# A change to a kernel

A Trainium2 kernel in Tile for eight cores. Each change is traced through the code before it is run; then its result is given, and at the end why.

## The inputs

From the reference program:

~~~python
kernel_name = 'mk_vit_tower_cls_d1_tok_img1024_r4_31c033'
~~~

The reference program's inputs, by name, type and shape, before any split over the cores:

~~~text
x: bfloat16 [64, 3, 96, 96]
cls_tok: bfloat16 [1, 1, 256]
L0_tok_W: bfloat16 [256, 768]
L0_tok_b: bfloat16 [256]
L0_tok_pos_embd: bfloat16 [1, 36, 256]
L0_attn_Wq: bfloat16 [256, 256]
L0_attn_Wk: bfloat16 [256, 256]
L0_attn_Wv: bfloat16 [256, 256]
L0_attn_Wo: bfloat16 [256, 256]
L0_ffn_gate_w: bfloat16 [16, 256]
L0_ffn_gate_bias: bfloat16 [16]
L0_ffn_w1: bfloat16 [16, 128, 256]
L0_ffn_w2: bfloat16 [16, 256, 128]
L0_ffn_w3: bfloat16 [16, 128, 256]
L0_ffn_ws1: bfloat16 [128, 256]
L0_ffn_ws2: bfloat16 [256, 128]
L0_ffn_ws3: bfloat16 [128, 256]
~~~

## The kernel

This version passes the check below.

~~~python
from contextlib import ExitStack
from concourse import bass, mybir
from concourse.replica_groups import get_cc_xor_peer_info
BF = mybir.dt.bfloat16
F32 = mybir.dt.float32
ALU = mybir.AluOpType
ACTF = mybir.ActivationFunctionType
AX = mybir.AxisListType
ET = mybir.EngineType
TILES = [(0, 3), (3, 3), (6, 2)]
BIG = 1.0e30
def input_shard_spec():
    e = ("core_a", "core_b", "hbm")
    return {
        "x": (e, None, None, None),
        "L0_ffn_w1": (e, None, None),
        "L0_ffn_w2": (e, None, None),
        "L0_ffn_w3": (e, None, None),
    }
def kernel(tc, ins, outs):
    nc = tc.nc
    ins = {k: v[tuple(slice(None) for _ in v.shape)] for k, v in ins.items()}
    out = outs[0][:, :, :]
    x = ins["x"]
    PE, V, S, G = nc.tensor, nc.vector, nc.scalar, nc.gpsimd
    with ExitStack() as ctx:
        const = ctx.enter_context(tc.tile_pool(name="const", bufs=1))
        work = ctx.enter_context(tc.tile_pool(name="work", bufs=2))
        small = ctx.enter_context(tc.tile_pool(name="small", bufs=6))
        hpool = ctx.enter_context(tc.tile_pool(name="hp", bufs=17))
        dpool = ctx.enter_context(tc.tile_pool(name="dram", bufs=1, space=bass.MemoryType.DRAM))
        psh = ctx.enter_context(tc.psum_pool(name="psh", bufs=1))
        psb = ctx.enter_context(tc.psum_pool(name="psb", bufs=1))
        turns, order = [0], [0, 1, 2, 3, 4]
        def ps(shape, dt=F32, bank=None):
            if bank is None:
                bank = order[turns[0] % 5]
                turns[0] += 1
            return psb.tile(shape, dt, name=f"b{bank}", tag=f"b{bank}")
        def f32(t):
            names = "abcde"[:len(t.shape) - 1]
            return t.rearrange(f"p {' '.join(names)} -> p ({' '.join(names)})").bitcast(F32)
        xs = const.tile([96, 3, 768], BF, name="xs")
        xv = x.rearrange("b c h w -> (b c h w)").rearrange("(j p f) -> p j f", j=3, p=96)
        for j in range(3):
            nc.sync.dma_start(out=xs[:, j, :], in_=xv[:, j, :])
        W_sb = const.tile([128, 2, 768], BF, name="W_sb")
        Wt_ = ins["L0_tok_W"].rearrange("(a p) d -> p a d", p=128)
        for a in range(2):
            nc.sync.dma_start(out=W_sb[:, a], in_=Wt_[:, a])
        w13 = const.tile([128, 2, 2, 256], BF, name="w13")
        w2n = const.tile([128, 2, 2, 128], BF, name="w2n")
        nc.sync.dma_start(out=w13[:, 0], in_=ins["L0_ffn_w1"].rearrange("e i d -> i e d"))
        nc.sync.dma_start(out=w13[:, 1], in_=ins["L0_ffn_w3"].rearrange("e i d -> i e d"))
        nc.sync.dma_start(out=w2n[:], in_=ins["L0_ffn_w2"].rearrange("e (a p) i -> p e a i", p=128))
        wz = const.tile([128, 256], BF, name="wz")
        V.memset(wz[:], 0.0)
        zt = const.tile([128, 1], F32, name="zt")
        V.memset(zt[:], 0.0)
        posb = const.tile([128, 256], BF, name="posb")
        V.memset(posb[:], 0.0)
        nc.sync.dma_start(out=posb[0:1, :], in_=ins["cls_tok"][0])
        nc.sync.dma_start(out=posb[1:37, :], in_=ins["L0_tok_pos_embd"][0])
        nc.sync.dma_start(out=posb[37:38, :], in_=ins["L0_tok_b"].unsqueeze(0))
        Wq = const.tile([128, 2, 256], BF, name="Wq")
        Wk = const.tile([128, 2, 256], BF, name="Wk")
        Wv = const.tile([128, 2, 256], BF, name="Wv")
        Wo = const.tile([128, 2, 256], BF, name="Wo")
        for t, n in ((Wk, "Wk"), (Wq, "Wq"), (Wv, "Wv"), (Wo, "Wo")):
            nc.sync.dma_start(out=t[:], in_=ins["L0_attn_" + n].rearrange("(a p) d -> p a d", p=128))
        gw = const.tile([16, 256], BF, name="gw")
        nc.sync.dma_start(out=gw[:], in_=ins["L0_ffn_gate_w"])
        gbias = const.tile([128, 16], BF, name="gbias")
        nc.sync.dma_start(out=gbias[:], in_=ins["L0_ffn_gate_bias"].partition_broadcast(128))
        ws13 = const.tile([128, 2, 256], BF, name="ws13")
        ws2 = const.tile([128, 2, 128], BF, name="ws2")
        nc.sync.dma_start(out=ws13[:, 0], in_=ins["L0_ffn_ws1"])
        nc.sync.dma_start(out=ws13[:, 1], in_=ins["L0_ffn_ws3"])
        nc.sync.dma_start(out=ws2[:], in_=ins["L0_ffn_ws2"].rearrange("(a p) i -> p a i", p=128))
        ident = const.tile([128, 128], BF, name="ident")
        G.memset(f32(ident[:]), 0.0)
        G.affine_select(out=ident[:], in_=ident[:], compare_op=ALU.not_equal, fill=1.0,
                        base=0, pattern=[[-1, 128]], channel_multiplier=1)
        nident = const.tile([128, 128], BF, name="nident")
        G.memset(f32(nident[:]), 0.0)
        G.affine_select(out=nident[:], in_=nident[:], compare_op=ALU.not_equal, fill=-1.0,
                        base=0, pattern=[[-1, 128]], channel_multiplier=1)
        sel_t = const.tile([128, 296], BF, name="sel")
        G.memset(sel_t[:].bitcast(F32), 0.0)
        sel = sel_t[:].rearrange("p (b n) -> p b n", n=37)
        G.affine_select(out=sel, in_=sel, compare_op=ALU.not_equal, fill=1.0,
                        base=-37, pattern=[[0, 8], [0, 37]], channel_multiplier=1)
        G.memset(sel[:, :, 0:1], 0.0)
        for r in (0, 64):
            G.affine_select(out=sel, in_=sel, compare_op=ALU.not_equal, fill=1.0,
                            base=-r, pattern=[[0, 8], [-1, 37]], channel_multiplier=1)
        patchT = const.tile([128, 6, 8, 37], BF, name="patchT")
        G.memset(patchT[:, :, :, 0:1], 0.0)
        mhalf = const.tile([128, 1], F32, name="mhalf")
        G.memset(mhalf[:], -0.5)
        hm = const.tile([128, 8], F32, name="hm")
        G.memset(hm[:], 1.0)
        G.affine_select(out=hm[:], in_=hm[:], compare_op=ALU.is_ge, fill=0.0,
                        base=0, pattern=[[-16, 8]], channel_multiplier=1)
        G.affine_select(out=hm[:], in_=hm[:], compare_op=ALU.is_ge, fill=0.0,
                        base=15, pattern=[[16, 8]], channel_multiplier=-1)
        hm4 = const.tile([128, 4], F32, name="hm4")
        G.tensor_tensor(out=hm4[:], in0=hm[:, 0:4], in1=hm[:, 4:8], op=ALU.add)
        cmask = const.tile([128, 37], BF, name="cmask")
        G.memset(cmask[:], 0.0)
        for r in (0, 64):
            G.affine_select(out=cmask[r:r + 64], in_=cmask[r:r + 64], compare_op=ALU.is_ge, fill=-BIG,
                            base=0, pattern=[[-1, 37]], channel_multiplier=1)
        pexp = []
        for T in range(3):
            t = const.tile([111, 18, 37], BF, name=f"pexp{T}")
            G.memset(t[:, 16:18, :], 0.0)
            pexp.append(t)
        qz = const.tile([128, 2, 8 * 148], BF, name="qz")
        V.memset(qz[:], 0.0)
        ptz = [const.tile([111, 6, 462], BF, name=f"ptz{T}") for T in range(3)]
        for T in range(2):
            S.copy(out=f32(ptz[T][:]), in_=zt[:111].broadcast_to([111, 1386]))
        vexp_t = const.tile([111, 8 * 306], BF, name="vexp")
        vexp = vexp_t[:].rearrange("p (b r g d) -> p b r g d", b=8, r=3, g=6)
        vsb = const.tile([111, 3, 3, 6, 17], BF, name="vsb")
        vdram = dpool.tile([296, 3, 6, 17], BF, name="vdram")
        gb05 = const.tile([128, 16], F32, name="gb05")
        gs8 = const.tile([128, 3, 8], F32, name="gs8")
        ob = const.tile([128, 3, 256], BF, name="ob")
        oall = const.tile([128, 3, 7, 256], BF, name="oall")
        G.memset(f32(ptz[2][:]), 0.0)
        G.memset(vexp_t[:].bitcast(F32), 0.0)
        G.memset(vsb[:, :, :, 5, 0:16], 0.0)
        G.memset(vsb[:, :, :, :, 16], 1.0)
        G.memset(gs8[:], -BIG)
        def filler(n, rhs, K, bank=None):
            if n:
                fill = ps([128, 256], F32, bank)
                for _ in range(n):
                    PE.matmul(fill[:], lhsT=wz[:K, 0:128], rhs=rhs, start=True, stop=True, skip_group_check=True)
        filler(14, wz[:], 128)
        xsv = xs[:].rearrange("p j (ph wp pw) -> p j wp ph pw", ph=8, wp=6)
        xg = const.tile([96, 3, 6, 8, 16], BF, name="xg")
        for j in range(3):
            V.tensor_copy(out=xg[:, j], in_=xsv[:, j])
        pT4 = patchT[:].rearrange("p (c u) b n -> p c u b n", u=2)
        pTf = patchT[:].rearrange("p k b n -> p k (b n)")
        sel_f = sel_t[:]
        WT = const.tile([128, 6, 2, 128], BF, name="WT")
        WTf = WT[:].rearrange("p k a e -> p k (a e)")
        wmine = const.tile([128, 2, 6, 128], BF, name="wmine")
        h_ps = []
        with tc.manual_schedule(engines={ET.PE}):
            for wp in range(6):
                p = ps([128, 8, 3, 6, 2], BF)
                pf = p[:].rearrange("p b c h u -> p (b c h u)")
                for j in range(3):
                    PE.transpose(pf[:, j * 96:(j + 1) * 96],
                                 xg[:, j, wp].rearrange("p a b -> p (a b)"), ident[0:96, 0:96])
                for u in range(2):
                    dst = pT4[:, :, u, :, 1 + wp:37:6]
                    src = p[:, :, :, :, u].rearrange("p b c h -> p c b h")
                    if u == 0 and wp % 3 < 2:
                        V.tensor_copy(out=dst, in_=src)
                    else:
                        S.copy(out=dst, in_=src)
            for k0 in (0, 3):
                p = psh.tile([128, 3, 2, 128], BF, name=f"w{k0}", tag=f"h{k0 // 3}")
                for k in range(3):
                    for a in range(2):
                        PE.transpose(p[:, k, a, :], W_sb[:, a, (k0 + k) * 128:(k0 + k + 1) * 128], ident[:])
                V.tensor_copy(out=WT[:, k0:k0 + 3], in_=p[:])
            for e in range(2):
                if e == 0:
                    p = psh.tile([128, 6, 128], BF, name="wm", tag="h2")
                else:
                    p = ps([128, 6, 128], BF)
                for m in range(2):
                    for a in range(2):
                        PE.transpose(p[:, 2 * m + a], w13[:, m, e, a * 128:(a + 1) * 128], ident[:])
                for a in range(2):
                    PE.transpose(p[:, 4 + a], w2n[:, e, a, :], ident[:])
                S.copy(out=wmine[:, e], in_=p[:])
            for T in range(3):
                h_ps.append(psh.tile([128, 256], F32, name=f"h{T}", tag=f"h{T}"))
            for T, (b0, ni) in enumerate(TILES):
                P, t0 = ni * 37, b0 * 37
                for k in range(6):
                    PE.matmul(h_ps[T][:P, :], lhsT=pTf[:, k, t0:t0 + P], rhs=WTf[:, k, :], start=(k == 0), stop=False)
                PE.matmul(h_ps[T][:P, :], lhsT=sel_f[:, t0:t0 + P], rhs=posb[:], start=False, stop=True)
            filler(8, WT[:, 0].rearrange("p a e -> p (a e)"), 128)
        walls = [const.tile([128, 8, 768], BF, name=f"wall{e}") for e in range(2)]
        def broadcast(e):
            with tc.collective(replica_groups=[list(range(8))], shared_outs=[walls[e][:]], sems=1) as cc:
                inc = cc.remote_dma_broadcast_einops(walls[e][:], wmine[:, e].rearrange("p s i -> p (s i)"),
                                                     remote_sem=cc.sems[0], repeat="R p f -> S p R f")
                cc.wait_inc(cc.sems[0], inc, acquire=[walls[e][:]])
        broadcast(0)
        xnT = const.tile([128, 2, 296], BF, name="xnT")
        x2T = const.tile([128, 2, 296], BF, name="x2T")
        kT = const.tile([128, 2, 296], BF, name="kT")
        kexp = const.tile([128, 2, 4, 296], BF, name="kexp")
        gT = const.tile([128, 2, 16], BF, name="gT")
        sts, mvs, rss, nbs, xns = {}, {}, {}, {}, {}
        sps, mxs, qps, os_, rcs, ons, oTs = {}, {}, {}, {}, {}, {}, {}
        def span(T):
            b0, ni = TILES[T]
            return b0, ni, ni * 37, b0 * 37
        def stats(T):
            stats_a(T)
            stats_b(T)
        def stats_a(T):
            P = span(T)[2]
            st = small.tile([128, 6], F32, name="st")
            V.bn_stats(out=st[:P], in_=h_ps[T][:P, :])
            sts[T] = st
        def stats_b(T):
            stats_c(T)
            stats_d(T)
        def stats_c(T):
            P, st = span(T)[2], sts[T]
            mv = small.tile([128, 2], F32, name="mv")
            V.bn_aggr(out=mv[:P], in_=st[:P])
            mvs[T] = mv
        def stats_d(T):
            P, mv = span(T)[2], mvs[T]
            rs = small.tile([128, 1], F32, name="rs")
            V.tensor_scalar(out=mv[:P, 1:2], in0=mv[:P, 1:2], scalar1=1e-5, scalar2=None, op0=ALU.add)
            G.tensor_tensor(out=rs[:P], in0=mv[:P, 1:2], in1=mhalf[:P], op=ALU.pow)
            rss[T] = rs
        def negmean(T):
            P = span(T)[2]
            nb = small.tile([128, 1], F32, name="nb")
            V.tensor_scalar(out=nb[:P], in0=mvs[T][:P, 0:1], scalar1=rss[T][:P], scalar2=-1.0, op0=ALU.mult, op1=ALU.mult)
            nbs[T] = nb
        def norm(T, act=False):
            P = span(T)[2]
            xn = work.tile([128, 256], BF, name="xn", bufs=3)
            if act:
                S.activation(out=xn[:P], in_=h_ps[T][:P, :], func=ACTF.Identity, scale=rss[T][:P], bias=nbs[T][:P])
            else:
                V.tensor_scalar(out=xn[:P], in0=h_ps[T][:P, :], scalar1=mvs[T][:P, 0:1], scalar2=rss[T][:P],
                                op0=ALU.subtract, op1=ALU.mult)
            xns[T] = xn
        def turn(T, dst, copy, bank):
            P, t0 = span(T)[2:]
            p = ps([128, 2, 112], BF, bank)
            for a in range(2):
                PE.transpose(p[:, a, :P], xns[T][:P, a * 128:(a + 1) * 128], ident[:P, :P])
            copy(out=dst[:, :, t0:t0 + P], in_=p[:, :, :P])
        def values(T, bank, copy):
            b0, ni, P, t0 = span(T)
            p = ps([128, 256], F32, bank)
            for a in range(2):
                PE.matmul(p[:P], lhsT=xnT[:, a, t0:t0 + P], rhs=Wv[:, a, :], start=(a == 0), stop=(a == 1))
            copy(out=vsb[:P, T, :, 0:5, 0:16], in_=p[:P, 0:240].rearrange("p (g r d) -> p r g d", r=3, d=16))
            copy(out=vsb[:P, T, 0, 5, 0:16], in_=p[:P, 240:256])
            nc.sync.dma_start(out=vdram[t0:t0 + P], in_=vsb[:P, T])
        def spread_values(lo, hi):
            for r in range(3):
                nc.sync.dma_start(out=vexp[r * 37:(r + 1) * 37, lo:hi, r].rearrange("k b g d -> k b (g d)"),
                                  in_=vdram[lo * 37:hi * 37, r].rearrange("(b k) g d -> k b (g d)", k=37))
        def projection(W, c, bank):
            p = ps([128, 296], F32, bank)
            for a in range(2):
                PE.matmul(p[:], lhsT=W[:, a, c * 128:(c + 1) * 128], rhs=xnT[:, a, :], start=(a == 0), stop=(a == 1))
            return p
        def mask_keys(c, ms):
            for m in ms:
                V.tensor_scalar(out=kexp[:, c, m, :], in0=kT[:, c, :], scalar1=hm4[:, m:m + 1], scalar2=None, op0=ALU.mult)
        def spread_queries(c):
            S.mul(out=qz[:, c].rearrange("p (b s) -> p b s", s=148)[:, :, :37],
                  in_=qps[c][:].rearrange("p (b t) -> p b t", t=37), mul=0.25)
        def scores(T, j, bank):
            b0, ni, P, t0 = span(T)
            s = ps([111, 2, 4, 37], F32, bank)
            PE.matmul(s[:P].rearrange("p c m k -> p (c m k)"), lhsT=sel_t[64 * j:64 * j + 64, t0:t0 + P],
                      rhs=cmask[64 * j:64 * j + 64].unsqueeze(1).broadcast_to([64, 8, 37]), start=True, stop=True)
            sps[T, j] = s
        def scores_of(T, j, c):
            b0, ni, P, t0 = span(T)
            for i in range(ni):
                b = b0 + i
                PE.matmul(sps[T, j][:P, c].rearrange("p m k -> p (m k)"),
                          lhsT=qz[64 * j:64 * j + 64, c, b * 148 - 37 * i:b * 148 - 37 * i + P],
                          rhs=kexp[64 * j:64 * j + 64, c, :, b * 37:(b + 1) * 37],
                          start=False, stop=True, skip_group_check=True)
        def maxima(T, j):
            P = span(T)[2]
            mx = small.tile([111, 8], BF, name="mx")
            V.tensor_reduce(out=mx[:P], in_=sps[T, j][:P].rearrange("p c m k -> p (c m) k"), axis=AX.X, op=ALU.max)
            mxs[T, j] = mx
        def shift(T, j):
            P = span(T)[2]
            PE.matmul(sps[T, j][:P].rearrange("p c m k -> p (c m k)"), lhsT=nident[:P, :P],
                      rhs=mxs[T, j][:P].unsqueeze(2).broadcast_to([P, 8, 37]), start=False, stop=True, skip_group_check=True)
        def exps(T, j):
            P = span(T)[2]
            S.activation(out=pexp[T][:P, 0:16].rearrange("p (c j m) k -> p c j m k", j=2, m=4)[:, :, j],
                         in_=sps[T, j][:P], func=ACTF.Exp)
        def probsT(T, bank, copies):
            P, ni = span(T)[2], span(T)[1]
            pef = pexp[T][:].rearrange("p h k -> p (h k)")
            pt = ps([111, 6, 112], BF, bank)
            for g in range(6):
                PE.transpose(pt[:, g, :P], pef[:P, g * 111:g * 111 + 111], ident[:P, :P])
            dst = ptz[T][:, :, :148 * ni].rearrange("p g (i s) -> p g i s", s=148)[:, :, :, :37]
            src = pt[:, :, 0:P].rearrange("p g (i t) -> p g i t", t=37)
            n = 6 // len(copies)
            for j, copy in enumerate(copies):
                copy(out=dst[:, j * n:(j + 1) * n], in_=src[:, j * n:(j + 1) * n])
        def attend(T, bank):
            b0, ni, P, t0 = span(T)
            o = ps([128, 18, 17], F32, bank)
            of = o[:].rearrange("p h d -> p (h d)")
            for g in range(6):
                for i in range(ni):
                    PE.matmul(of[:, g * 51:g * 51 + 51], lhsT=ptz[T][:, g, i * 111:i * 111 + 128],
                              rhs=vexp[:, b0 + i, :, g, :],
                              start=(i == 0), stop=(i == ni - 1))
            os_[T] = o
        def recip(T):
            P, o = span(T)[2], os_[T]
            rc = small.tile([111, 16], F32, name="rc")
            V.reciprocal(out=rc[:P], in_=o[:P, 0:16, 16])
            rcs[T] = rc
        def scale(T):
            P, o, rc = span(T)[2], os_[T], rcs[T]
            on = work.tile([111, 16, 16], BF, name="on", bufs=3)
            V.tensor_tensor(out=on[:P], in0=o[:P, 0:16, 0:16], in1=rc[:P].unsqueeze(2).broadcast_to([P, 16, 16]), op=ALU.mult)
            ons[T] = on
        def oturn(T, copy, bank):
            P = span(T)[2]
            onf = ons[T][:].rearrange("p h d -> p (h d)")
            p = ps([128, 2, 112], BF, bank)
            for a in range(2):
                PE.transpose(p[:, a, :P], onf[:P, a * 128:(a + 1) * 128], ident[:P, :P])
            oT = work.tile([128, 2, 111], BF, name="oT", bufs=3)
            copy(out=oT[:, :, :P], in_=p[:, :, :P])
            oTs[T] = oT
        def project(T):
            P = span(T)[2]
            for a in range(2):
                PE.matmul(h_ps[T][:P, :], lhsT=oTs[T][:, a, :P], rhs=Wo[:, a, :], start=False, stop=(a == 1), skip_group_check=True)
        wsT = const.tile([128, 6, 128], BF, name="wsT")
        def shared_weights(bank):
            p = ps([128, 6, 128], BF, bank)
            for s_ in range(6):
                m, a = divmod(s_, 2)
                PE.transpose(p[:, s_], ws13[:, m, a * 128:(a + 1) * 128] if m < 2 else ws2[:, a, :], ident[:])
            return p
        def gate_logits(T):
            P, t0 = span(T)[2:]
            for a in range(2):
                PE.matmul(lg[:P, T, :], lhsT=x2T[:, a, t0:t0 + P], rhs=gT[:, a, :], start=(a == 0), stop=(a == 1))
        Vc, Sc = V.tensor_copy, S.copy
        with tc.manual_schedule(engines={ET.PE, ET.Activation, ET.DVE, ET.Pool}):
            stats(0)
            stats(1)
            negmean(0)
            stats(2)
            norm(0, act=True)
            norm(1)
            turn(0, xnT, Sc, 0)
            G.tensor_scalar(out=gb05[:], in0=gbias[:], scalar1=0.5, scalar2=None, op0=ALU.add)
            filler(2, xns[0][:111, :], 111, 3)
            norm(2)
            turn(1, xnT, Sc, 1)
            values(0, 4, Vc)
            turn(2, xnT, Sc, 2)
            values(1, 3, Sc)
            kp = [projection(Wk, 0, 0)]
            S.copy(out=kT[:, 0, :], in_=kp[0][:])
            mask_keys(0, (0, 1, 2, 3))
            kp.append(projection(Wk, 1, 1))
            S.copy(out=kT[:, 1, :], in_=kp[1][:])
            mask_keys(1, (0, 1, 2))
            qps[0] = projection(Wq, 0, 2)
            spread_queries(0)
            S.activation(out=kexp[:, 1, 3, :], in_=kp[1][:], func=ACTF.Copy, scale=hm4[:, 3:4])
            qps[1] = projection(Wq, 1, 3)
            spread_queries(1)
            values(2, 4, Sc)
            spread_values(0, 6)
            spread_values(6, 8)
            scores(0, 0, 0)
            scores(0, 1, 2)
            scores_of(0, 0, 0)
            scores_of(0, 1, 0)
            scores(1, 0, 1)
            scores(1, 1, 3)
            scores_of(0, 0, 1)
            maxima(0, 0)
            scores_of(0, 1, 1)
            maxima(0, 1)
            for j in range(2):
                scores_of(1, j, 0)
                scores_of(1, j, 1)
                maxima(1, j)
            for j in range(2):
                shift(0, j)
                exps(0, j)
            for j in range(2):
                scores(2, j, (4, 0)[j])
                scores_of(2, j, 0)
                scores_of(2, j, 1)
                maxima(2, j)
            gate0 = small.tile([111, 1], BF, name="gate0")
            G.tensor_copy(out=gate0[:74], in_=mxs[2, 1][:74, 0:1])
            broadcast(1)
            for j in range(2):
                shift(1, j)
                exps(1, j)
            probsT(0, 2, (Vc,))
            for j in range(2):
                shift(2, j)
                exps(2, j)
            probsT(1, 1, (Vc,))
            tl = const.tile([1, 1], F32, name="tl")
            S.activation(out=tl[:], in_=pexp[2][0:1, 15, 0:1], func=ACTF.Silu)
            attend(0, 3)
            recip(0)
            probsT(2, 0, (Vc,))
            attend(1, 4)
            scale(0)
            recip(1)
            p = ps([128, 2, 16], BF, 3)
            for a in range(2):
                PE.transpose(p[:, a], gw[:, a * 128:(a + 1) * 128], ident[:16, :16])
            S.copy(out=gT[:], in_=p[:])
            attend(2, 2)
            scale(1)
            recip(2)
            oturn(0, Sc, 1)
            scale(2)
            oturn(1, Sc, 0)
            project(0)
            oturn(2, Sc, 3)
            stats_a(0)
            project(1)
            stats_a(1)
            mv2 = small.tile([128, 2, 2], F32, name="mv2")
            rs2 = small.tile([128, 2], F32, name="rs2")
            for T in range(2):
                V.bn_aggr(out=mv2[:111, T], in_=sts[T][:111])
                mvs[T], rss[T] = mv2[:, T], rs2[:, T:T + 1]
            V.tensor_scalar(out=mv2[:111, :, 1], in0=mv2[:111, :, 1], scalar1=1e-5, scalar2=None, op0=ALU.add)
            G.tensor_tensor(out=rs2[:111], in0=mv2[:111, :, 1], in1=mhalf[:111].broadcast_to([111, 2]), op=ALU.pow)
            project(2)
            stats_a(2)
            stats_c(2)
            stats_d(2)
            negmean(0)
            p = shared_weights(4)
            norm(0, act=True)
            lg = ps([128, 3, 16], F32, 0)
            V.memset(lg[64:128], 0.0)
            norm(1)
            filler(11, ons[2][:].rearrange("p h d -> p (h d)")[:74], 74, 1)
            turn(0, x2T, Sc, 2)
            norm(2)
            turn(1, x2T, Sc, 3)
            turn(2, x2T, Vc, 1)
            gate_logits(0)
            gate_logits(1)
            gate_logits(2)
            V.tensor_copy(out=wsT[:, 0:3], in_=p[:, 0:3])
            V.tensor_copy(out=wsT[:, 3:6], in_=p[:, 3:6])
            N = 111
            th = const.tile([128, 3, 16], F32, name="th")
            S.activation(out=th[:N], in_=lg[:N], func=ACTF.Tanh, scale=0.5)
            sb = const.tile([128, 3, 4, 4], F32, name="sb")
            sbf = sb[:].rearrange("p t g e -> p t (g e)")
            V.scalar_tensor_tensor(out=sbf[:N], in0=th[:N], scalar=0.5, in1=gb05[:N].unsqueeze(1).broadcast_to([N, 3, 16]),
                                   op0=ALU.mult, op1=ALU.add)
            V.tensor_reduce(out=gs8[:N, :, 0:4], in_=sb[:N], axis=AX.X, op=ALU.max)
            m8 = const.tile([128, 3, 8], F32, name="m8")
            for T in range(3):
                V.max(out=m8[:N, T, :], in_=gs8[:N, T, :])
            V.memset(m8[:N, :, 2:8], -2 * BIG)
            gr = const.tile([128, 3, 8], F32, name="gr")
            for T in range(3):
                V.match_replace(out=gr[:N, T, :], in_to_replace=m8[:N, T, :], in_values=gs8[:N, T, :], imm_value=2 * BIG)
            pen = const.tile([128, 3, 4], F32, name="pen")
            V.tensor_scalar(out=pen[:N], in0=gr[:N, :, 0:4], scalar1=BIG, scalar2=-BIG, op0=ALU.is_lt, op1=ALU.mult)
            sm2 = const.tile([128, 3, 16], F32, name="sm2")
            V.tensor_tensor(out=sm2[:N].rearrange("p t (g e) -> p t g e", g=4), in0=sb[:N],
                            in1=pen[:N].unsqueeze(3).broadcast_to([N, 3, 4, 4]), op=ALU.add)
            n8 = const.tile([128, 3, 8], F32, name="n8")
            rep = const.tile([128, 3, 16], F32, name="rep")
            for T in range(3):
                V.max(out=n8[:N, T, :], in_=sm2[:N, T, :])
            V.memset(n8[:N, :, 4:8], -2 * BIG)
            for T in range(3):
                V.match_replace(out=rep[:N, T, :], in_to_replace=n8[:N, T, :], in_values=sm2[:N, T, :], imm_value=2 * BIG)
            sc = const.tile([128, 3, 16], F32, name="sc")
            sc_ins = G.tensor_scalar(out=sc[:N], in0=th[:N], scalar1=0.5, scalar2=0.5, op0=ALU.mult, op1=ALU.add)
            comb = const.tile([128, 3, 16], BF, name="comb")
            V.scalar_tensor_tensor(out=comb[:N], in0=rep[:N], scalar=BIG, in1=sc[:N], op0=ALU.is_gt, op1=ALU.mult)
            cT = const.tile([16, 3, 111], BF, name="cT")
            cdram = dpool.tile([16, 333], BF, name="cdram")
            cball = const.tile([128, 16, 296], BF, name="cball")
            def spread_comb():
                p = ps([16, 3, 112], BF)
                for T in range(3):
                    PE.transpose(p[:, T, :N], comb[:N, T, :], ident[:N, :N])
                V.tensor_copy(out=cT[:], in_=p[:, :, :N])
                nc.sync.dma_start(out=cdram[:], in_=cT[:].rearrange("e t n -> e (t n)"))
                rows = cdram[:].rearrange("(r e) t -> e r t", e=2)
                for k in range(4):
                    nc.sync.dma_start(out=cball[:, k * 4:(k + 1) * 4, :],
                                      in_=rows[k // 2, k % 2 * 4:k % 2 * 4 + 4, 0:296].partition_broadcast(128))
            wsrc = [walls[e // 8][:, e % 8, :] for e in range(16)]
            wsrc.append(wsT[:].rearrange("p s i -> p (s i)"))
            us, sls, hts = [], [], []
            turns[0], order[:] = 0, (2, 3, 1, 4, 0)
            def expert(e):
                w = wsrc[e]
                p1, p3 = ps([128, 296]), ps([128, 296])
                for p, o in ((p1, 0), (p3, 256)):
                    for a in range(2):
                        PE.matmul(p[:], lhsT=w[:, o + a * 128:o + (a + 1) * 128], rhs=x2T[:, a, :],
                                  start=(a == 0), stop=(a == 1))
                sl = hpool.tile([128, 296], BF, name="sl")
                S.activation(out=sl[:], in_=p1[:], func=ACTF.Silu)
                u = hpool.tile([128, 296], BF, name="u")
                S.copy(out=u[:], in_=p3[:])
                sls.append(sl)
                us.append(u)
            def hidden(*experts):
                for e in experts:
                    ht = hpool.tile([128, 296], BF, name="ht")
                    V.tensor_tensor(out=ht[:], in0=us[e][:], in1=sls[e][:], op=ALU.mult)
                    hts.append(ht)
            def weigh(*experts):
                for e in experts:
                    hc = hpool.tile([128, 296], BF, name="hc")
                    (G if e % 4 == 3 else V).tensor_tensor(out=hc[:], in0=cball[:, e], in1=hts[e][:], op=ALU.mult)
                    hts[e] = hc
            def y_matmul(T, e):
                P, t0 = span(T)[2:]
                PE.matmul(h_ps[T][:P, :], lhsT=hts[e][:, t0:t0 + P], rhs=wsrc[e][:, 512:768],
                          start=False, stop=(e == 16), skip_group_check=True)
            with tc.issue_after(sc_ins.ins):
                G.memset(f32(oall[:]), 0.0)
            for e in range(4):
                expert(e)
            hidden(0, 1)
            for e in range(4, 14):
                expert(e)
                if e == 5:
                    spread_comb()
                if e > 4:
                    hidden(e - 3)
            weigh(0, 1, 2, 3)
            expert(14)
            hidden(11, 12)
            weigh(4, 5, 6, 7)
            expert(15)
            hidden(13, 14)
            weigh(8, 9, 10, 11)
            expert(16)
            hidden(15, 16)
            weigh(12, 13, 14, 15)
            yt = ps([128, 2, 74])
            for e in range(17):
                y_matmul(0, e)
                for a in range(2):
                    PE.matmul(yt[:, a, :], lhsT=wsrc[e][:, 512 + a * 128:512 + (a + 1) * 128], rhs=hts[e][:, 222:296],
                              start=(e + a == 0), stop=(e == 16), skip_group_check=True)
            yts = const.tile([128, 2, 74], BF, name="yts")
            S.copy(out=yts[:], in_=yt[:])
            for e in range(8):
                y_matmul(1, e)
            for a in range(2):
                PE.matmul(h_ps[2][:74, a * 128:(a + 1) * 128], lhsT=yts[:, a, :], rhs=ident[:], start=False, stop=True,
                          skip_group_check=True)
            for e in range(8, 17):
                y_matmul(1, e)
        ov = out.rearrange("(r b) n d -> r (b n) d", r=8)
        with tc.collective(replica_groups=[list(range(8))], shared_outs=[oall[:]], sems=5) as cc:
            done = {}
            for T in (0, 2, 1):
                P, t0 = span(T)[2:]
                (S.copy if T == 2 else V.tensor_copy)(out=ob[:P, T, :], in_=h_ps[T][:P, :])
                for arm in tc.SwitchCoreId([ET.Pool, ET.SP], n=256):
                    rank = arm.logical % 8
                    peers = [get_cc_xor_peer_info(arm.logical - rank + r, r, node_id_4=arm.node_id_4) for r in range(8)]
                    if rank == 0:
                        nc.sync.dma_start(out=ov[0, t0:t0 + P, :], in_=ob[:P, T, :])
                        cc.wait_entry_barrier(synchronizes=[oall[:, T]])
                        cc.wait_inc(cc.sems[T], sum(bin(p.peer_dma_mask).count("1") for p in peers[1:]),
                                    acquire=[oall[:, T]])
                        nc.sync.dma_start(out=ov[1:8, t0:t0 + P, :].rearrange("r p d -> p r d"), in_=oall[:P, T])
                    else:
                        p = peers[rank]
                        n = bin(p.peer_dma_mask).count("1")
                        sent = done.setdefault(n, (*cc.sems, None)[3 + len(done)])
                        cc.remote_dma(oall[:P, T, rank - 1, :], ob[:P, T, :], remote_sem=cc.sems[T], pid=p.peer_pid,
                                      routing_id=p.peer_routing_id, dma_engine_mask=p.peer_dma_mask, local_sem=sent)
                        cc.wait_inc(sent, n, acquire_for_writing=[ob[:P, T, :]], block_collective=T == 1)
~~~

## The check

Each version is built for the chip and then run in the instruction-level simulator with its race detector on. The run must end, and the outputs must be finite and agree with the reference within bounds. A version can fail by a data race, a semaphore race, a deadlock, NaN or inf, wrong values, a read of memory that it has not written, or a refusal by the build. The simulator fills memory that was never written with NaN and refuses most reads of bytes that still belong to an earlier tile. Tile gives a tile its slot at its first write; tiles of one tag take their slots in the order in which the code first writes them, while other ready work may be reordered; a deadlock over slots is found when the kernel is built.

## Change 1, to the kernel above

~~~diff
--- before.py
+++ after.py
@@ -185,7 +185,8 @@
             for T in range(3):
                 h_ps.append(psh.tile([128, 256], F32, name=f"h{T}", tag=f"h{T}"))
             for T, (b0, ni) in enumerate(TILES):
-                P, t0 = ni * 37, b0 * 37
+                t0 = b0 * 37
+                P = min(128, 296 - t0)
                 for k in range(6):
                     PE.matmul(h_ps[T][:P, :], lhsT=pTf[:, k, t0:t0 + P], rhs=WTf[:, k, :], start=(k == 0), stop=False)
                 PE.matmul(h_ps[T][:P, :], lhsT=sel_f[:, t0:t0 + P], rhs=posb[:], start=False, stop=True)
@@ -539,8 +540,8 @@
                     (G if e % 4 == 3 else V).tensor_tensor(out=hc[:], in0=cball[:, e], in1=hts[e][:], op=ALU.mult)
                     hts[e] = hc
             def y_matmul(T, e):
-                P, t0 = span(T)[2:]
-                PE.matmul(h_ps[T][:P, :], lhsT=hts[e][:, t0:t0 + P], rhs=wsrc[e][:, 512:768],
+                t0 = span(T)[3]
+                PE.matmul(h_ps[T][:], lhsT=hts[e][:, t0:t0 + 128], rhs=wsrc[e][:, 512:768],
                           start=False, stop=(e == 16), skip_group_check=True)
             with tc.issue_after(sc_ins.ins):
                 G.memset(f32(oall[:]), 0.0)
~~~

### Trace

1. The diff, hunk by hunk.
- Hunk 1, the embedding loop: `P` becomes `min(128, 296 - t0)`. It touches the output rows of `h_ps[T]` (psh tags h0, h1, h2) and the lhsT slices of `pTf` and `sel_f`.
- Hunk 2, `y_matmul`: the output becomes all of `h_ps[T][:]` and lhsT becomes `hts[e][:, t0:t0 + 128]`. No pool, tag, semaphore or new tile changes.

2. Hunk 1 by hand. TILES gives t0 = 0, 111, 222.
- T=0: P = min(128, 296) = 128, columns 0:128.
- T=1: min(128, 185) = 128, columns 111:239.
- T=2: min(128, 74) = 74, columns 222:296, as before.

`h_ps[T]` is `[128, 256]` F32, so 128 rows exist, and 256 fp32 are 1024 bytes of a 2 KiB bank. lhsT with 128 columns is a full stationary operand, legal for the array. `ni` is still unpacked and unused, which is harmless.

3. Are the extra `pTf` columns written before use? For T=0 they are tokens 111..127 (image 3), for T=1 tokens 222..238 (image 6). Column 0 of each image is written by `G.memset(patchT[:, :, :, 0:1], 0.0)`. Columns 1..36 are written for wp = 0..5 by `dst = pT4[:, :, u, :, 1 + wp:37:6]`, over both u and all 8 images. At wp=0 these are 1, 7, ..., 31; at wp=5 they are 6, ..., 36. The whole tile was already read by the three old slices taken together, so the new reads touch only written bytes, and the copies they depend on precede the matmuls in the code.

4. The `sel_f` side: `sel_t` is zeroed in full, then `affine_select` runs over all 8 × 37 columns. Columns 111:128 and 222:239 lie inside 296. `posb` is memset in full before its DMAs. Closed.

5. Do the PSUM bits hold for rows 111..127? The k=0 matmul has `start=(k == 0)` and now covers 128 rows and 256 columns, so it overwrites them and sets the bits. k=1..5 and the `sel_f` matmul add on the same 128 rows. Rows 111..127 therefore hold finite embeddings of the next tile's tokens.

Before the change, 111 rows already reached quadrant 3 (96..127). The PSUM page of the Trainium skill says a start clears by bank and written quadrants, so the cleared region is the same.

6. Next writer: `project(T)` writes `h_ps[T][:P, :]` with P from `span`, thus 111, with `start=False`. Rows 0..110 accumulate. Rows 111..127 keep their data with bits set. No start matmul hits banks h0..h2 again: the later `ps` tiles come from psb tags b0..b4, and nothing else is allocated from psh.

7. `y_matmul` by hand. Could t0 + 128 pass column 296? T=0 gives 0:128 and T=1 gives 111:239; T=2 would give 222:350, out of bounds. The calls are `y_matmul(0, e)` for e in 0..16, then `y_matmul(1, e)` for 0..7 and 8..16. Tile 2 goes through `yt`, `yts` and the separate matmul to `h_ps[2][:74, ...]`. No call has T=2, so the suspicion closes.

8. Are `hts[e]` columns 111:128 and 222:239 written? `hc` and `ht` are written whole, `out=hc[:]` and `out=ht[:]`, `[128, 296]`. hts[16] stays `ht`, also whole. The factor `cball[:, e]` is filled over `0:296` from `cdram`; `cT` has 333 columns, all copied from `p[:, :, :N]`. The sources `us` and `sls` come from 296-column matmuls. All are finite.

9. Does a wrong row reach a result? Output row r depends only on lhsT column r, so rows 0..110 receive the same sums as before. Rows 111..127 collect another tile's token contributions. The readers are `stats_a` and `norm` with `[:P]`, P=111, and the final copy `in_=h_ps[T][:P, :]`, P=111 again from `span`. `ob[:P]`, the remote sends and `oall[:P]` use the same P. The surplus rows are never read.

10. Ordering. `norm` reads h_ps before `y_matmul` writes it; the wider write still covers the rows read, so the tracked dependency remains. ACT or DVE readers and PE are in the same bank and same four quadrants as before, so no new bank pairing appears. The final copy follows all 17 matmuls of its tile.

11. Does the leaked name `P` alter anything? After the loop it is 74 in both versions. The nested functions that use `P` assign their own, and the final collective assigns `P, t0` afresh.

12. Weighing. No fault was found. The riskiest access is accumulation with `start=False` onto rows 111..127 by `y_matmul`; it is closed by hunk 1, whose k=0 start matmul writes those rows, and by the final `[:P]` read. The out-of-range slice for T=2 is not called. The forecast is a pass.

Verdict before the run: it passes the check (chance of passing: 95 in 100).

### Result

The version passed the check.

## Why change 1 passed

A near version read memory that it had not written, or went out of bounds:

~~~text
concourse.bass_interp.WorkerFailure: Worker process crashed during simulation: 2 (exit code 1), 5 (exit code 1), 6 (exit code 1), 7 (exit code 1), 8 (exit code 1)
Worker 2 raised RuntimeError: Attempt to read data for psum tensor h0_308 (id: 12) accessed memory that's potentially conflicting with
- w0_276 (line 169, id: 8)
(The other workers' errors are in this exception's `raised`, and on stderr.)
~~~

From that version to this one:

~~~diff
--- before.py
+++ after.py
@@ -186,5 +186,6 @@
                 h_ps.append(psh.tile([128, 256], F32, name=f"h{T}", tag=f"h{T}"))
             for T, (b0, ni) in enumerate(TILES):
-                P, t0 = ni * 37, b0 * 37
+                t0 = b0 * 37
+                P = min(128, 296 - t0)
                 for k in range(6):
                     PE.matmul(h_ps[T][:P, :], lhsT=pTf[:, k, t0:t0 + P], rhs=WTf[:, k, :], start=(k == 0), stop=False)
~~~

The change widens `y_matmul` to all 128 rows of `h_ps[T][:]` with `start=False`, so PE adds onto rows 111 to 127. It could most easily have broken there: bank tag h0 was used before by the bf16 transpose tile `w0`, h1 by `w3`, and an accumulating matmul adds onto the old bytes where their written bit is set.

What keeps it right is `P = min(128, 296 - t0)`: for T=0 and T=1 it gives 128, so the `start=(k == 0)` matmul overwrites all 128 rows in the h tile's own name before any accumulation.

The near version keeps `P, t0 = ni * 37, b0 * 37`, so P is 111 and rows 111 to 127 of `h0` still hold `w0` data. Its message reports this without naming rows: a read for psum tensor `h0_308` meets memory of `w0_276`. It does not name the reader either, but `y_matmul(0, e)` is the only access to `h0` beyond row 110. The rule, that most reads of bytes that still belong to an earlier tile are refused, comes from the check's text and the message.

The surplus rows reach no result: output row r depends on lhsT column r alone, and the copy to `ob` reads `[:P]` with P=111. The added lhsT columns, 111:128 and 222:239, stay inside 296.

On a chip. No chip run of this version is shown, and a pass in the simulator leaves that open.

The trace in hindsight. Step 5 decided it: the k=0 start matmul covers 128 rows, so the later accumulation finds data of its own tile. Step 12 named the same access and line. The trace did not mention that `w0` and `w3` had held those banks, the hazard the near version met; its reason closes that all the same. The counts recheck: 128, 128 and 74 rows; calls of `y_matmul` only with T of 0 and 1; 17 experts for each. One sentence is too wide: step 9 says that the surplus rows are never read, but `y_matmul` accumulates onto them, and the near version's message counts that as a read; the sentence holds only for the readers that feed a result. The pass settles for the simulator the wider lhsT slices and the accumulation onto rows 111 to 127.

To carry over. When an accumulating matmul is widened to more PSUM rows, check that the matmul that starts the group covers those rows too, above all where the bank held another tile before.
